# A change to a kernel

A Trainium2 kernel in raw Bass. Each change is traced through the code before it is run; then its result is given, and at the end why.

## The inputs

From the reference program:

~~~python
kernel_name = 'mk_adaln_d2_jaxref_r8_f7acf5'
~~~

The reference program's inputs, by name, type and shape:

~~~text
L0_attn_x: float32 [2, 1024, 256]
L0_attn_Wq: float32 [256, 256]
L0_attn_bq: float32 [256]
L0_attn_Wk: float32 [256, 256]
L0_attn_bk: float32 [256]
L0_attn_Wv: float32 [256, 256]
L0_attn_bv: float32 [256]
L0_ffn_gate_w: float32 [64, 256]
L0_ffn_gu_w: float32 [64, 128, 256]
L0_ffn_dp_w: float32 [64, 256, 64]
L0_ffn_sh_gate_w: float32 [64, 256]
L0_ffn_sh_up_w: float32 [64, 256]
L0_ffn_sh_down_w: float32 [256, 64]
L0_ffn_sh_gate1_w: float32 [1, 256]
L0_c: float32 [2, 256]
L0_wmod: float32 [256, 1536]
L1_attn_W_query: float32 [256, 256]
L1_attn_W_key: float32 [256, 256]
L1_attn_W_value: float32 [256, 256]
L1_attn_W_out: float32 [256, 256]
L1_attn_b_out: float32 [256]
L1_ffn_W_q: float32 [256, 128]
L1_ffn_keys: float32 [2, 64, 64]
L1_ffn_down_embed: float32 [512, 256]
L1_ffn_up_embed: float32 [512, 256]
L1_ffn_gate_w: float32 [256, 1024]
L1_ffn_up_w: float32 [256, 1024]
L1_ffn_down_w: float32 [1024, 256]
L1_c: float32 [2, 256]
L1_wmod: float32 [256, 1536]
~~~

## The kernel

This version passes the check below. Parts that the changes do not touch are left out, as marked.

~~~python
from contextlib import ExitStack
import concourse.bass as bass
from concourse import mybir
F32 = mybir.dt.float32
F32R = mybir.dt.float32r
BF16 = mybir.dt.bfloat16
U32 = mybir.dt.uint32
I32 = mybir.dt.int32
F16 = mybir.dt.float16
ALU = mybir.AluOpType
ACT = mybir.ActivationFunctionType
AX = mybir.AxisListType
P = 128
BATCH, SEQ, D = 2, 1024, 256
T = BATCH * SEQ
NT = T // P
TB = SEQ // P
KC = D // P
GW = 512
NG = T // GW
GB = SEQ // GW
EPS = 1e-5
E0, I0, TOPK = 64, 64, 8
SLOTS = (T * TOPK + E0 * (P - 1)) // P
UNITS0 = (SLOTS + 1) // 2
HEADS, HD = 16, 16
# ... lines 27 to 30 left out
SHIFT_A, SCALE_A, GATE_A, SHIFT_B, SCALE_B, GATE_B = range(6)
HQ = 4
MASKED = -1.0e30
REPLACED = -3.0e38
C_ID, C_MS, C_MT, C_N = 0, 128, 256, 384
# ... lines 36 to 43 left out
        self.sem, self.n = sem, 0
# ... lines 45 to 47 left out
def build(nc, a):
    ctx = ExitStack()
    held = []
    def sem(name):
        held.append(nc.alloc_semaphore(name=name))
        return held[-1]
# ... lines 54 to 59 left out
    with ctx:
# ... lines 61 to 64 left out
        ps = ctx.enter_context(nc.psum_tensor("ps", [P, 8, GW], F32))
        consts = sb(ctx, "consts", [P, C_N])
        cbf = sb(ctx, "cbf", [P, 384], BF16)
        x_tok = sb(ctx, "x_tok", [P, NT, D])
# ... lines 69 to 75 left out
        half = sb(ctx, "minus_half", [P, NT])
# ... lines 77 to 80 left out
        ident = consts[:, C_ID:C_ID + P]
        ident_b = cbf[:, 0:P]
        mask_s = cbf[:, P:2 * P]
# ... lines 84 to 113 left out
        def ln_modulate(layer, shift, scale, g, bank):
            for c in range(KC):
                last = nc.scalar.activation(h_t[:, c, g * GW:(g + 1) * GW], ps[:, bank + c, :], ACT.Identity,
                                            bias=mod_col(layer, shift, c, g // GB),
                                            scale=mod_col(layer, scale, c, g // GB))
            return last
        def high_h(layer, shift, scale, g, bank):
            for c in range(KC):
                last = nc.scalar.activation(h_hi[:, c, g * GW:(g + 1) * GW], ps[:, bank + c, :], ACT.Identity,
                                            bias=mod_col(layer, shift, c, g // GB),
                                            scale=mod_col(layer, scale, c, g // GB))
# ... lines 125 to 162 left out
        def ffn(tag, layer, pairs, w_ap, weighted, raw_in, homes, side=None, prepare=None, kept_out=None,
                ahead=None, tail=None, front=None, s_wst=None, spare=None):
            with ExitStack() as st:
# ... lines 166 to 195 left out
                with nc.Block() as block:
                    @block.sync
                    def _(sp):
                        def load(b, q, slot):
# ... lines 200 to 207 left out
                            if weighted:
                                if fixed and q == 0:
                                    sp.wait_ge(s_wst, 16 * GB * (b + 1))
# ... lines 211 to 215 left out
                                for e in range(2):
                                    row = wt_dram[bass.ds(rows_at[e], 1), b * SEQ:(b + 1) * SEQ]
                                    sp.dma_start(wbc[e * (P // 2):(e + 1) * (P // 2), slot, :],
                                                 row.to_broadcast([P // 2, SEQ])).then_inc(wb_in[slot], 16)
# ... lines 220 to 392 left out
                    def _(dve):
# ... lines 394 to 414 left out
                        def add_back(b):
                            for t in range(TB):
                                dve.wait_ge(s_tr, b * TB + t + 1)
                                nc.vector.tensor_tensor(x_tok[:, b * TB + t, :], ps[:, 4 + t % 4, 0:D],
                                                        x_tok[:, b * TB + t, :], ALU.add).then_inc(s_add, 1)
# ... lines 420 to 500 left out
        late = swap[:, 3 * KC * D:3 * KC * D + 2 * TB * TOPK + D]
        late_weight = late[:, 0:TB * TOPK].rearrange("p (t k) -> p t k", t=TB)
        late_slot = late[:, TB * TOPK:2 * TB * TOPK].bitcast(I32)
        late_gate = late[:, 2 * TB * TOPK:]
        with ExitStack() as st:
# ... lines 506 to 534 left out
            s_proj, s_pev_a, s_pev_d, s_cb = [sem(n) for n in ("a_proj", "a_pev_act", "a_pev_dve", "a_cb")]
# ... lines 536 to 540 left out
            with nc.Block() as block:
# ... lines 542 to 570 left out
                def _(act):
# ... lines 572 to 582 left out
                    for g in range(NG):
                        if g + 1 < NG:
                            modulate(g + 1)
                        for m in range(KC):
                            act.wait_ge(s_proj, 6 * g + m + 1)
# ... lines 588 to 590 left out
                def _(dve):
# ... lines 592 to 614 left out
                    for g in range(NG):
# ... lines 616 to 618 left out
                        for m in range(KC):
                            dve.wait_ge(s_proj, 6 * g + 2 + m + 1)
                            nc.vector.tensor_scalar(kt[:, m, g * GW:(g + 1) * GW], ps[:, 4 + m, :],
                                                    bqk[:, 1, m:m + 1], None, ALU.add).then_inc(s_pev_d, 1)
                        for m in range(2):
                            dve.wait_ge(s_proj, 6 * g + 4 + m + 1)
# ... lines 625 to 637 left out
                def _(pool):
                    nc.gpsimd.memset(half[:, :], -0.5).then_inc(s_half, 1)
# ... lines 640 to 650 left out
                def _(pe):
# ... lines 652 to 665 left out
                    for g in range(NG):
# ... lines 667 to 681 left out
                        for w in range(2):
                            for m in range(KC):
# ... lines 684 to 687 left out
                                last.then_inc(s_proj, 1)
                        for m in range(2):
# ... lines 690 to 700 left out
                            last.then_inc(s_proj, 1)
# ... lines 702 to 707 left out
            s_sc, s_mx, s_exp, s_pt, s_ptd, s_pta, s_av, s_out = [sem(n) for n in
# ... lines 709 to 781 left out
            s_ac, s_w1, s_wmod1, s_mod1, s_modf, s_modr = [sem(f"d_{n}") for n in ("sum", "w1", "wmod1", "mod1", "mod1_out", "mod1_ready")]
# ... lines 783 to 789 left out
            with nc.Block() as block:
# ... lines 791 to 824 left out
                def _(pe):
# ... lines 826 to 865 left out
                    def turned(g):
# ... lines 867 to 1004 left out
                def _(act):
# ... lines 1006 to 1014 left out
                    def exponentials(g):
                        act.wait_ge(s_exi, g + 1)
                        nc.scalar.activation(ex[:, 4 * g:4 * g + 4, :], ex[:, 4 * g:4 * g + 4, :], ACT.Exp)
                        nc.scalar.activation(esg[:, 4 * g:4 * g + 4], lg[:, 4 * g:4 * g + 4, E0], ACT.Exp,
                                             scale=-1.0).then_inc(s_exd, 1)
                    for t in range(NT + 1):
                        if t < NT:
                            n = (t % TB + 1) * P
                            act.wait_ge(s_mx, t + 1)
# ... lines 1024 to 1064 left out
                    def hits(t):
                        act.wait_ge(s_dist, t + 1)
                        nc.scalar.activation(op16[t % 3][:, KP:, :], op16[t % 3][:, KP:, :], ACT.Relu, bias=1.0,
                                             scale=-1.0).then_inc(s_opa, 1)
                    def shared_out(t):
                        act.wait_ge(s_shd_p, t + 1)
                        nc.scalar.activation(xn[:, t, :], ps[:, S_BANK0[t % 4], 0:D], ACT.Copy,
                                             scale=esg[:, t:t + 1]).then_inc(s_she, 1)
# ... lines 1073 to 1109 left out
                def _(dve):
# ... lines 1111 to 1148 left out
                    for t in range(NT + 1):
                        if t < NT:
# ... lines 1151 to 1155 left out
                            nc.vector.tensor_scalar(nmx[:, t:t + 1], mx[:, t:t + 1], -(D ** -0.5), None,
                                                    ALU.mult).then_inc(s_mx, 1)
# ... lines 1158 to 1288 left out
                    def guarded(part):
                        step = mod_link(dve)
                        dve.wait_ge(s_modf, 12 * part + 12)
# ... lines 1292 to 1318 left out
                    dve.wait_ge(s_early, GB)
# ... lines 1320 to 1384 left out
        rzb0 = sb(ctx, "rzb0", [P, KC, SEQ])
        wo = sb(ctx, "wo", [P, KC, D])
        bo = sb(ctx, "bo", [P, KC])
        s_wo = sem("f_wo")
        NU = BATCH * HEADS
        NV = NU // HQ
        KR = 6 * HD
        KM = KR + 3
        STORED = 16 * 2 * HQ
        s_last = [sem("f_last0"), sem("f_last1")]
        cx = raw[:, :, :].rearrange("p q n -> p (q n)")[:, 0:2 * SEQ].rearrange("p (a n) -> p a n", a=2)
        def store_last(engine, half, heads=range(HQ)):
            v, b, cols = NV - 1, BATCH - 1, slice(half * GW, (half + 1) * GW)
            for h in heads:
                u = (v * HQ + h) % HEADS
                at = slice((u % TB) * HD, (u % TB + 1) * HD)
                for dst, r in ((cxt, 32 * h), (zb, 32 * h + HD)):
                    engine.dma_start(dst[at, u // TB, b * SEQ + half * GW:b * SEQ + (half + 1) * GW].bitcast(F32),
                                 cx[r:r + HD, v % 2, cols]).then_inc(s_last[half], 16)
# ... lines 1404 to 1412 left out
        with ExitStack() as vst:
            vs = sb(vst, "v_ones", [P, NU, TB, 2 * HD])
            qk = sb(vst, "qk", [P, 2, 2 * HQ, SEQ], BF16)
            qk_t = h_t[:, :, :].bitcast(BF16).rearrange("p k (s h n) -> p (k s) h n", s=1, h=HQ)
            qs = [qk[:, 0, 0:HQ, :], qk[:, 0, HQ:, :], qk_t[:, 0]]
            ks = [qk[:, 1, 0:HQ, :], qk[:, 1, HQ:, :], qk_t[:, 1]]
# ... lines 1419 to 1422 left out
            causal = sb(vst, "causal", [P, SEQ])
            qk_in = [sem(f"f_qk{i}") for i in range(3)]
            s_sts = [sem(f"e_st{i}") for i in range(4)]
            def load_qk(sp, v):
                slot = v % 3
                rows = qk_dram.rearrange("w n (u d) t -> w n d u t", d=HD)
                for r, n in ((0, 3), (3, 2), (5, 1)):
                    for i in range(n):
                        at = slice(r + i, KR, 6)
                        sp.dma_start(qs[slot][at, :, :],
                                     rows[0, i, :, v * HQ:(v + 1) * HQ, :]).then_inc(qk_in[slot], 16)
                        sp.dma_start(ks[slot][at, :, :],
                                     rows[1, 3 - n, :, v * HQ:(v + 1) * HQ, :]).then_inc(qk_in[slot], 16)
            rest = rzb0[:, :, :].rearrange("p k (r n) -> p (k r) n", n=GW)
# ... lines 1437 to 1446 stand in the diff
                m, w = divmod(j % 4, 2)
                return GB + (j - NJ) // 4, w, m
            def projected(j):
                b, n = divmod(j, 4 * GB)
                m, n = divmod(n, 2 * GB)
                return b * GB + n // 2, n % 2, m
# ... lines 1453 to 1456 left out
            with ExitStack() as st:
                tiles = [(0, j) for j in range(4)] + [(1, j) for j in range(8)]
                NTI = len(tiles)
# ... lines 1460 to 1466 stand in the diff
                entries = []
                for v in range(NV + 1):
# ... lines 1469 to 1477 stand in the diff
                ahead = place[0, HQ * TB] + 1 + EARLY
                counted = [n for n, (v, i) in enumerate(entries) if not isinstance(i, tuple)] + [len(entries)]
                due = [counted[min(len(counted) - 1, ahead + (at * 3 + min(h, 2) + 1) * (HQ * TB + 1) // (3 * NTI)
                                   + min(LEAD, at * LEAD // NTI))] for at in range(NV * NTI) for h in range(HQ)]
                p_pre = xn[:, :, :].rearrange("p (r a) d -> p r (a d)", a=2)
                p_post = rzb0[:, :, :].rearrange("p k (r n) -> p (k r) n", n=GW)
                diagonal = [n for n, (g, j) in enumerate(tiles) if j >= 4 * g]
# ... lines 1485 to 1493 left out
                masked = sb(st, "masked", [P, 2, SEQ])
                s_si, s_mx, s_dch, s_mp, s_rows, s_st, s_exp, s_av, s_cx, s_fill, s_msk = [sem(f"f_{n}") for n in
# ... lines 1496 to 1499 left out
                for n, (v, i) in enumerate(entries):
# ... lines 1501 to 1503 left out
                    s_at.append(first)
                    s_wide = wide
                    taken = range(first, first + (2 if wide else 1))
                    s_free.append(max((s_used[p] for p in taken if s_used[p] is not None), default=None))
                    for p in taken:
# ... lines 1509 to 1523 stand in the diff
                def width(n):
                    g, j = tiles[n]
                    return (4 * g + 4 - max(4 * g, j)) * P
                with nc.Block() as block:
                    @block.sync
                    def _(sp):
                        def rows(v):
                            slot = v % 3
                            sp.wait_ge(s_mx, place[v, HQ * TB] + 1)
                            sp.dma_start(qs[slot][KR:KM, :, :].rearrange("p h (i q) -> p (h i) q", q=P),
                                         mrow[:, :]).then_inc(s_rows, 16)
                        def store(v):
                            b = v // (NV // BATCH)
                            sp.wait_ge(s_cx, 2 * (v + 1))
                            for h in range(HQ):
# ... lines 1539 to 1541 left out
                                for dst, r in ((cxt, 32 * h), (zb, 32 * h + HD)):
                                    sp.dma_start(dst[at, k, b * SEQ:(b + 1) * SEQ].bitcast(F32),
                                                 cx[r:r + HD, v % 2, :]).then_inc(s_cst[v % 2], 16)
                        def store_parts(j):
                            g, w, m = projected(j) if j < NJ else late_projected(j)
                            b, col = g // GB, (g % GB) * GW
                            sp.wait_ge(s_p3, j + 1)
                            sp.dma_start(qk_dram[w, :, b * D + m * P:b * D + (m + 1) * P, col:col + GW]
                                         .rearrange("n p c -> p n c"), parts[:, j % 4]).then_inc(s_sts[j % 4], 16)
                        for j in range(NJ):
# ... lines 1552 to 1557 left out
                        sp.wait_ge(s_proj, NJ)
                        rows(0)
                        sp.wait_ge(s_vp, TB // 2)
# ... lines 1561 to 1563 left out
                        for v in range(NV):
                            if v and v + 2 < NV and v + 2 != NV // BATCH:
                                sp.wait_ge(s_st, v * STEPS)
                                load_qk(sp, v + 2)
                            if v + 2 == NV // BATCH:
                                for j in range(NJ, 2 * NJ):
                                    store_parts(j)
                                for i in range(4):
                                    sp.wait_ge(s_sts[i], 16 * NG)
                                sp.wait_ge(s_st, v * STEPS)
# ... lines 1574 to 1581 stand in the diff
                                rows(v + 1)
                        sp.wait_ge(s_cx, 2 * NV - 1)
                        store_last(sp, 0)
                    @block.gpsimd
                    def _(pool):
                        fetched = [0]
                        def fetch(count):
# ... lines 1589 to 1602 stand in the diff
                                                    ALU.subtract).then_inc(s_p3, 1)
                        fetch(5)
                        for j in range(NJ):
                            pool.wait_ge(s_p2, j + 1)
                            if j >= 4:
                                pool.wait_ge(s_sts[j % 4], 16 * (j // 4))
                            nc.gpsimd.tensor_tensor(part3[:, j % 4, :], rest[:, j % 4, :], part2[:, j % 4, :],
                                                    ALU.subtract).then_inc(s_p3, 1)
# ... lines 1611 to 1623 stand in the diff
                                pool.wait_ge(s_exp, (at + 1) * HQ)
                                here = p_tiles(at)[:, :, 0:P]
# ... lines 1626 to 1644 stand in the diff
                    @block.tensor
                    def _(pe):
                        def max_item(v, n):
                            at = place[v, n]
                            bank = row_bank(at)
                            if at == 0:
                                pe.wait_ge(s_h, GB - 1)
                                pe.wait_ge(s_v, NT // BATCH // 2)
                            if s_free[at] is not None:
                                pe.wait_ge(s_mx, s_free[at] + 1)
# ... lines 1655 to 1657 left out
                            if n == HQ * TB:
                                pe.wait_ge(s_mp, v + 1)
                                nc.tensor.transpose(ps[0:3 * HQ * TB, bank, 0:64].bitcast(BF16), mparts[:, :],
                                                    ident_b).then_inc(s_si, 1)
# ... lines 1662 to 1664 left out
                            h, i = divmod(n, TB)
                            k = (i + 1) * P
                            for lo in range(0, k, GW):
                                wd = min(GW, k - lo)
                                out = ps[:, bank + lo // GW, 0:wd]
                                last = nc.tensor.matmul(out, qs[v % 3][0:KR, h, i * P:(i + 1) * P],
                                                        ks[v % 3][0:KR, h, lo:lo + wd], start=True, stop=True)
                            last.then_inc(s_si, 1)
                        def st_tile(v, n, h):
                            g, j = tiles[n]
                            q0 = max(4 * g, j)
                            wd = width(n)
                            s = (v * NTI + n) * HQ + h
                            if n == 0 and h == 0:
# ... lines 1679 to 1688 stand in the diff
                            last = nc.tensor.matmul(out, ks[v % 3][0:KM, h, j * P:(j + 1) * P],
                                                    qs[v % 3][0:KM, h, q0 * P:q0 * P + wd], start=True, stop=True)
                            last.then_inc(s_st, 1)
                        def av_tiles(at):
                            v, n = divmod(at, NTI)
                            g, j = tiles[n]
                            off = (max(4 * g, j) - 4 * g) * P
                            if j == 0 and at:
                                pe.wait_ge(s_cx, 2 * v + g)
# ... lines 1698 to 1705 stand in the diff
                                pe.wait_ge(s_exp, (at + 1) * HQ)
                            for h in range(HQ):
                                last = nc.tensor.matmul(ps[32 * h:32 * h + 32, AV, off:GW], vs[:, v * HQ + h, j, :],
# ... lines 1709 to 1713 left out
                        def product(j, k):
# ... lines 1715 to 1721 left out
                            if k == KC - 1:
                                ins.then_inc(s_proj, 1)
                        def valued(t, banked):
                            if banked:
                                pe.wait_ge(s_rest, banked)
                            for k in range(KC):
                                last = nc.tensor.matmul(v_psum(t), h_t[:, k, t * P:(t + 1) * P],
                                                        wqkv1[:, 2, k, :], start=k == 0, stop=k == KC - 1)
# ... lines 1730 to 1743 stand in the diff
                            else:
                                for t in range(TB + 2 * which, TB + 2 * which + 2):
                                    for k in range(KC):
                                        last = nc.tensor.matmul(ps[:, bank, (t % 2) * D:(t % 2 + 1) * D],
                                                                late_h[:, k, t % 4 * P:(t % 4 + 1) * P],
                                                                wqkv1[:, 2, k, :], start=k == 0, stop=k == KC - 1)
                            last.then_inc(s_si, 1)
                        transposed(1)
                        for j in range(NJ):
                            for k in range(KC):
                                product(j, k)
# ... lines 1755 to 1757 left out
                        for n, e in enumerate(entries[0:ahead]):
                            max_item(*e)
                        for at in range(NV * NTI):
                            v, n = divmod(at, NTI)
                            for h in range(HQ):
                                st_tile(v, n, h)
                                for e in entries[done:due[at * HQ + h]]:
# ... lines 1765 to 1768 left out
                        for at in range(NV * NTI - LAG, NV * NTI):
                            av_tiles(at)
                    @block.scalar
                    def _(act):
                        def context(v, g):
                            act.wait_ge(s_av, v * NTI + (4 if g == 0 else NTI))
# ... lines 1775 to 1780 left out
                        def first(j):
                            act.wait_ge(s_proj, j + 1)
                            if j >= 4:
                                act.wait_ge(s_sts[j % 4], 16 * (j // 4))
                            nc.scalar.copy(part1[:, j % 4, :], ps[:, 2 + j % 4, :]).then_inc(s_p1, 1)
# ... lines 1786 to 1794 stand in the diff
                        def values_out(g):
                            for t in range(4 * g, 4 * g + 4):
                                act.wait_ge(s_vp, 2 * g + (t % 4) // 2 + 1)
                                nc.scalar.copy(v_tile(t), v_bank(t)).then_inc(s_v, 1)
                        modulate(1)
                        split(0)
# ... lines 1801 to 1806 stand in the diff
                            v, n = divmod(at, NTI)
                            w = width(n)
# ... lines 1809 to 1814 left out
                            for h in range(HQ):
                                s = at * HQ + h
# ... lines 1817 to 1822 stand in the diff
                        def maximum(v, n):
                            at = place[v, n]
# ... lines 1825 to 1831 stand in the diff
                                    dve.wait_ge(s_rows, 16 * v)
                                nc.vector.tensor_copy(mrow[:, :], ps[0:3 * HQ * TB, bank, 0:64].bitcast(BF16))\
                                    .then_inc(s_mx, 1)
# ... lines 1835 to 1837 left out
                            if at >= 2:
                                dve.wait_ge(s_mx, at - 1)
                            nc.vector.tensor_tensor_reduce(
                                masked[:, at % 2, 0:k], ps[:, bank:bank + (k + GW - 1) // GW, :]
                                .rearrange("p a n -> p (a n)")[:, 0:k],
                                causal[:, SEQ - k:SEQ], 1.0, REPLACED, ALU.add, ALU.max,
                                accum_out=hmax[:, v % 2, n:n + 1]).then_inc(s_mx, 1)
                        def minus_max(v):
                            m = hmax[:, v % 2, :]
                            part = [mparts[:, n * HQ * TB:(n + 1) * HQ * TB] for n in range(3)]
# ... lines 1848 to 1850 left out
                            dve.wait_ge(s_mx, place[v, HQ * TB - 1] + 1)
                            if v:
                                dve.wait_ge(s_si, place[v - 1, HQ * TB] + 1)
                            link(nc.vector.tensor_scalar(part[0], m, -1.0, None, ALU.mult), 0)
                            link(nc.vector.scalar_tensor_tensor(hrest[:, :], m, -1.0, part[0], ALU.mult, ALU.subtract), 1)
                            link(nc.vector.tensor_copy(part[1], hrest[:, :]), 2)
                            nc.vector.tensor_tensor(part[2], hrest[:, :], part[1], ALU.subtract).then_inc(s_mp, 1)
                        def remainder(j):
                            dve.wait_ge(s_p1, j + 1)
                            if j >= 4:
                                dve.wait_ge(s_p3, j - 3)
# ... lines 1862 to 1879 stand in the diff
                                dve.wait_ge(s_p3, NJ + 4)
                            for t in range(4 * g, 4 * g + 4):
# ... lines 1882 to 1888 stand in the diff
                            if kind == "product":
                                j = which
                                dve.wait_ge(s_sts[j % 4], 16 * (j // 4))
                                nc.vector.tensor_copy(part1[:, j % 4, :], ps[:, bank, :]).then_inc(s_late_p1, 1)
                                dve.wait_ge(s_late_p1, j - NJ + 1)
                                if j >= NJ + 2:
                                    dve.wait_ge(s_p3, j - 1)
                                return nc.vector.tensor_tensor(late_rest[:, j % 2, :], ps[:, bank, :],
                                                               part1[:, j % 4, :], ALU.subtract)
                            for t in range(TB + 2 * which, TB + 2 * which + 2):
# ... lines 1899 to 1916 stand in the diff
                            if n == HQ * TB - 1:
                                minus_max(v)
                        dve.wait_ge(s_st, (NV - 2) * STEPS)
                        for i in range(2):
                            dve.wait_ge(s_cst[i], STORED * (NV // BATCH // 2))
                        link = chain("f_norm", dve)
                        for g in range(GB):
                            normed(g, link)
                        for i in range(2):
                            dve.wait_ge(s_cst[i], STORED * (NV // 2 - 1))
                        for g in range(GB, NG):
                            normed(g, link, (0,))
                        dve.wait_ge(s_cst[0], STORED * (NV // 2))
                        dve.wait_ge(s_last[0], STORED)
                        normed(GB, link, (1,))
        with ExitStack() as keep:
# ... lines 1933 to 1945 left out
            with ExitStack() as mid:
# ... lines 1947 to 1971 left out
                eqs = [sb(mid, "eq", [P, NKEY, TOPK])[:, :, :],
                       wo[:, :, :].rearrange("p k n -> p (k n)").rearrange("p (n j) -> p n j", j=TOPK)]
# ... lines 1974 to 1993 left out
                def front_tensor(pe, u):
                    def projected(g, bank):
                        for m in range(KC):
                            for k in range(KC):
                                last = nc.tensor.matmul(ps[:, bank + m, :], wo[:, k, m * P:(m + 1) * P],
                                                        h_t[:, k, g * GW:(g + 1) * GW], start=k == 0, stop=k == KC - 1)
                        last.then_inc(s_o, 1)
                    def back(g, bank):
                        pe.wait_ge(s_gate, g + 1)
                        for i in range(2):
                            for t in range(2):
                                for c in range(KC):
                                    at = (2 * i + t) * P
                                    last = nc.tensor.transpose(ps[:, bank + i, t * D + c * P:t * D + (c + 1) * P],
                                                               out_t[:, g % 2, c, at:at + P], ident)
                            last.then_inc(s_tr, 1)
                    def turned(g, bank):
# ... lines 2011 to 2069 left out
                def front_scalar(act, u, weights):
                    def gated(g, bank):
# ... lines 2072 to 2074 left out
                        for m in range(KC):
                            last = nc.scalar.activation(out_t[:, g % 2, m, :], ps[:, bank + m, :], ACT.Identity,
                                                        bias=bg[:, m, g // GB:g // GB + 1],
                                                        scale=mod_col(1, GATE_A, m, g // GB))
# ... lines 2079 to 2111 left out
                def front_vector(dve, at):
# ... lines 2113 to 2129 left out
                    if at == 0:
# ... lines 2131 to 2141 left out
                        normed(GB + 1, link, (1,)).then_inc(s_cn, 1)
# ... lines 2143 to 2284 left out
            with ExitStack() as st:
# ... lines 2286 to 2313 left out
                with nc.Block() as block:
                    @block.sync
                    def _(sp):
                        for i in range(NP):
                            b, t = divmod(2 * i, TB)
                            sp.wait_ge(s_add, i + 1)
                            sp.dma_start(a["out"][b, t * P:(t + 2) * P, :].rearrange("(t p) d -> p t d", p=P),
                                         x_tok[:, 2 * i:2 * i + 2, :]).then_inc(s_store, 16)
# ... lines 2322 to 2356 left out
                    def _(dve):
# ... lines 2358 to 2364 left out
                        def masked(j):
# ... lines 2366 to 2391 left out
                        def add(i):
                            dve.wait_ge(s_tr, i + 1)
                            nc.vector.tensor_tensor(x_tok[:, 2 * i:2 * i + 2, :],
                                                    ps[:, back_bank(i), :].rearrange("p (t d) -> p t d", t=2),
                                                    x_tok[:, 2 * i:2 * i + 2, :], ALU.add).then_inc(s_add, 1)
# ... lines 2397 to 2429 left out
                    def _(pe):
# ... lines 2431 to 2487 left out
                        def back(i):
# ... lines 2489 to 2553 left out
    for half in range(2):
# ... lines 2555 to 2583 left out
~~~

## The check

Each version is built for the chip and then run in the instruction-level simulator with its race detector on. The run must end, and the outputs must be finite and agree with the reference within bounds. A version can fail by a data race, a semaphore race, a deadlock, NaN or inf, wrong values, a read of memory that it has not written, or a refusal by the build. The simulator fills memory that was never written with NaN and refuses most reads of bytes that still belong to an earlier tile.

## Change 1, to the kernel above

~~~diff
--- before.py
+++ after.py
@@ -1437,10 +1437,12 @@
             late_h = sb(vst, "late_h", [P, KC, GW])
             late_rows = sb(vst, "late_rows", [P, 4, D])
             late_rest = late_rows[:, :, :].rearrange("p (r a) d -> p r (a d)", a=2)
+            diags = [late_h[:, :, :].rearrange("p k (i n) -> p (k i) n", n=P),
+                     late_rows[:, :, :].rearrange("p t (i n) -> p (t i) n", n=P)]
             s_ln, s_lnt, s_h, s_proj, s_vp, s_p1, s_rest, s_p2, s_p3, s_v, s_ones = [sem(f"e_{n}") for n in
                 ("ln", "lnt", "h", "proj", "vproj", "p1", "rest", "p2", "p3", "v", "ones")]
             s_back = [sem(f"e_back{n}") for n in range(2)]
-            s_sum, s_late_p1, s_late_p2 = [sem(f"e_{n}") for n in ("sum", "late_p1", "late_p2")]
+            s_late_p1, s_late_p2, s_diag, s_summed = [sem(f"e_{n}") for n in ("late_p1", "late_p2", "diagonals", "summed")]
             NJ = 4 * GB
             back = vs[:, HEADS:].rearrange("p u t n -> p (u t n)").rearrange("p (s k d) -> p s k d", s=2, k=TOPK)
             def late_projected(j):
@@ -1460,7 +1462,8 @@
                 STEPS = NTI * HQ
                 LAG = 2
                 EARLY, LATE_ROWS, LEAD = 5, 3, 9
-                LATE_V, FIRST_LATE = NV // BATCH - 1, (2, 14)
+                SUM_AFTER = {(0, 0): 0, (0, 4): 1, (0, 18): 2, (1, 2): 3, (1, 15): 4, (1, 24): 5, (2, 9): 6, (2, 20): 7}
+                LATE_AFTER = {(2, 24 + i): (0, i) for i in range(8)} | {(3, 4 + i): (1, i) for i in range(8)}
                 late_items = [[("turned", GB + g, c) for c in range(KC)]
                               + [("product", j, None) for j in range(NJ + 4 * g, NJ + 4 * g + 4)]
                               + [("value", p, None) for p in range(2 * g, 2 * g + 2)] for g in range(GB)]
@@ -1469,9 +1472,11 @@
                     for n in range(HQ * TB):
                         if v < NV:
                             entries.append((v, n))
-                            if v == LATE_V:
-                                entries.extend((v, late_items[g][n - FIRST_LATE[g]]) for g in range(GB)
-                                               if 0 <= n - FIRST_LATE[g] < len(late_items[g]))
+                            if (v, n) in SUM_AFTER:
+                                entries.append(("late", ("sum", SUM_AFTER[v, n], None)))
+                            if (v, n) in LATE_AFTER:
+                                g, i = LATE_AFTER[v, n]
+                                entries.append(("late", late_items[g][i]))
                         if v and n == (LATE_ROWS if v > 1 else 0):
                             entries.append((v - 1, HQ * TB))
                 place = {e: n for n, e in enumerate(entries)}
@@ -1509,15 +1514,16 @@
                         s_used[p] = n
                 row_bank = lambda at: S_RING[s_at[at]]
                 ST, AV = 2, 5
-                FETCHED = {(0, 0): 2, (0, 1): 2, (0, 2): 2, (0, 3): 6, (0, 8): 2, (0, 9): 2, (0, 10): 2, (0, 11): 2,
-                           (1, 0): 2, (1, 1): 2, (1, 2): 2, (1, 3): 6}
-                LATE_POW = ((0, 3), (1, 10))
-                SUMMED = {(1, 6): 10, (1, 12): 11, (1, 20): 12, (2, 5): 13, (2, 18): 14, (2, 24): 15}
-                LATE_STATS = {(1, 14): GB, (2, 25): GB + 1}
-                LATE_ROWS_AT = {(1, 24): GB, (3, 12): GB + 1}
+                FETCHED = {(0, 0): 4, (0, 1): 3, (0, 2): 3, (0, 3): 8, (0, 8): 2, (0, 9): 2, (0, 10): 2, (0, 11): 4}
+                LATE_POW = ((0, 9), (1, 3))
+                LATE_STATS = {(1, 6): GB, (2, 21): GB + 1}
+                LATE_ROWS_AT = {(2, 22): GB, (3, 2): GB + 1}
+                DIAG_AT = {(0, n): (4 + i // 2, i % 2) for i, n in enumerate((0, 1, 2, 3, 5, 6, 8, 9))}
+                def late_place(kind, which, c=None):
+                    return place["late", (kind, which, c)] + 1
                 PARTED = {}
                 for j in range(NJ, 2 * NJ):
-                    index = place[LATE_V, ("product", j, None)]
+                    index = place["late", ("product", j, None)]
                     at = next(n for n, d in enumerate(due) if d > index) // HQ
                     PARTED.setdefault(divmod(next(n for n in range(at, NV * NTI) if n % NTI in diagonal), NTI),
                                       []).append(j)
@@ -1574,8 +1580,7 @@
                                 load_qk(sp, v + 2)
                             if v:
                                 store(v - 1)
-                            if v == NV // BATCH:
-                                sp.wait_ge(s_sum, TB)
+                            if v == 0:
                                 sp.dma_start(wo[:, :, :], a["wo1"].rearrange("(k p) n -> p k n", p=P)).then_inc(s_wo, 16)
                                 sp.dma_start(bo[:, :], a["bo1"]).then_inc(s_wo, 16)
                             if v + 1 < NV:
@@ -1589,14 +1594,14 @@
                             for n in range(fetched[0], fetched[0] + count):
                                 t, k = divmod(n, TOPK)
                                 if k == 0 and t >= 2:
-                                    pool.wait_ge(s_sum, t - 1)
+                                    pool.wait_ge(s_si, late_place("sum", t - 2))
                                 nc.gpsimd.indirect_dma_start(
                                     back[:, t % 2, k, :], None, y_dram,
                                     bass.IndirectOffsetOnAxis(ap=late_slot[:, n:n + 1].bitcast(U32), axis=0))\
                                     .then_inc(s_back[t % 2], 16)
                             fetched[0] += count
                         def late_parts(j):
-                            pool.wait_ge(s_mx, place[LATE_V, ("product", j, None)] + 1)
+                            pool.wait_ge(s_mx, late_place("product", j))
                             nc.gpsimd.tensor_copy(part2[:, j % 4, :], late_rest[:, j % 2, :]).then_inc(s_late_p2, 1)
                             pool.wait_ge(s_late_p2, j - NJ + 1)
                             nc.gpsimd.tensor_tensor(part3[:, j % 4, :], late_rest[:, j % 2, :], part2[:, j % 4, :],
@@ -1611,13 +1616,7 @@
                             fetch(1)
                         fetch(3)
                         nc.gpsimd.memset(vs[:, 0:HEADS, :, HD:], 1.0).then_inc(s_ones, 1)
-                        pool.wait_ge(s_p3, NJ)
-                        pool.wait_ge(s_ones, 1)
-                        nc.gpsimd.memset(ks[0][KR:KM, :, :], 1.0).then_inc(s_ones, 1)
-                        pool.wait_ge(s_ones, 2)
-                        pool.wait_ge(s_vp, TB // 2)
-                        pool.wait_ge(s_proj, NJ)
-                        fetch(2 * TOPK)
+                        fetch(2 * TOPK + 4)
                         for v in range(NV):
                             for n in diagonal:
                                 at = v * NTI + n
@@ -1626,19 +1625,14 @@
                                 nc.gpsimd.affine_select(here, here, pattern=[[0, HQ], [1, P]], base=0,
                                                         channel_multiplier=-1, compare_op=ALU.is_ge,
                                                         fill=0.0).then_inc(s_msk, 1)
-                                if v == 0 and n in diagonal[2:4]:
-                                    other = 1 + diagonal[2:4].index(n)
-                                    pool.wait_ge(s_msk, diagonal.index(n) + 1)
-                                    nc.gpsimd.memset(ks[other][KR:KM, :, :], 1.0).then_inc(s_fill, 1)
-                                    pool.wait_ge(s_fill, other)
                                 if (v, n) in FETCHED:
                                     fetch(FETCHED[v, n])
                                 if (v, n) == LATE_POW[0]:
                                     ln_pool(pool, 2, (GB,))
                                 if (v, n) == LATE_POW[1]:
                                     ln_pool(pool, 2, (GB + 1,))
-                                if (v, n) == (1, 11):
-                                    pool.wait_ge(s_sum, TB)
+                                if (v, n) == (1, 3):
+                                    pool.wait_ge(s_mx, late_place("sum", TB - 1))
                                     nc.gpsimd.memset(vs[:, HEADS:, :, HD:], 1.0).then_inc(s_ones, 1)
                                 for j in PARTED.get((v, n), ()):
                                     late_parts(j)
@@ -1679,10 +1673,11 @@
                                 pe.wait_ge(s_rows, 16 * (v + 1))
                             if s == 0:
                                 pe.wait_ge(s_rest, NJ)
-                                pe.wait_ge(s_ones, 2)
+                                pe.wait_ge(s_ones, 1)
+                                pe.wait_ge(s_fill, 1)
                                 pe.wait_ge(s_v, TB)
                             if s in (STEPS, 2 * STEPS):
-                                pe.wait_ge(s_fill, s // STEPS)
+                                pe.wait_ge(s_fill, s // STEPS + 1)
                             if s >= 3:
                                 pe.wait_ge(s_exp, s - 2)
                             out = ps[:, ST + s % 3, 0:wd]
@@ -1698,8 +1693,8 @@
                             if at == 0:
                                 pe.wait_ge(s_v, TB)
                             if at == NV // BATCH * NTI:
-                                pe.wait_ge(s_mx, place[LATE_V, ("value", TB // 2 - 1, None)] + 1)
-                                pe.wait_ge(s_ones, 3)
+                                pe.wait_ge(s_mx, late_place("value", TB // 2 - 1))
+                                pe.wait_ge(s_ones, 2)
                             if n in diagonal:
                                 pe.wait_ge(s_msk, v * len(diagonal) + diagonal.index(n) + 1)
                             else:
@@ -1730,14 +1725,20 @@
                             if t % 2:
                                 last.then_inc(s_vp, 1)
                         def late_item(bank, kind, which, c):
-                            if kind == "turned":
+                            if kind == "sum":
+                                pe.wait_ge(s_diag, 2 * which + 2)
+                                pe.wait_ge(s_back[which % 2], 16 * TOPK * (which // 2 + 1))
+                                for k in range(TOPK):
+                                    last = nc.tensor.matmul(ps[:, bank, 0:D], diags[which % 2][:, k, :],
+                                                            back[:, which % 2, k, :], start=k == 0, stop=k == TOPK - 1)
+                            elif kind == "turned":
                                 pe.wait_ge(s_ln, which - GB + 1)
                                 for i in range(4):
                                     last = nc.tensor.transpose(ps[:, bank, i * P:(i + 1) * P],
                                                                late_rows[:, i, c * P:(c + 1) * P], ident)
                             elif kind == "product":
                                 g, w, m = late_projected(which)
-                                pe.wait_ge(s_mx, place[LATE_V, ("turned", g, KC - 1)] + 1)
+                                pe.wait_ge(s_mx, late_place("turned", g, KC - 1))
                                 for k in range(KC):
                                     last = nc.tensor.matmul(ps[:, bank, :], wqkv1[:, w, k, m * P:(m + 1) * P],
                                                             late_h[:, k, :], start=k == 0, stop=k == KC - 1)
@@ -1786,9 +1787,18 @@
                         def second(j):
                             act.wait_ge(s_rest, j + 1)
                             nc.scalar.copy(part2[:, j % 4, :], rest[:, j % 4, :]).then_inc(s_p2, 1)
+                        def diagonals(n, half):
+                            if n >= 2 and half == 0:
+                                act.wait_ge(s_si, late_place("sum", n - 2))
+                            for k in range(4 * half, 4 * half + 4):
+                                last = nc.scalar.activation(diags[n % 2][:, k, :], ident, ACT.Copy,
+                                                            scale=late_weight[:, n, k:k + 1])
+                            last.then_inc(s_diag, 1)
                         def split(g):
                             for j in range(4 * g, 4 * g + 4):
                                 first(j)
+                                if j % 2:
+                                    diagonals(g, j // 2 % 2)
                                 if j % 4:
                                     second(j - 1)
                             second(4 * g + 3)
@@ -1801,6 +1811,9 @@
                         split(1)
                         for g in range(GB):
                             values_out(g)
+                        for n in range(2, 4):
+                            for part in range(2):
+                                diagonals(n, part)
                         nc.scalar.activation(unread[:, :], consts[:, 0:1], ACT.Exp)
                         act.wait_ge(s_p3, NJ)
                         for at in range(NV * NTI):
@@ -1817,6 +1830,8 @@
                                 act.wait_ge(s_st, s + 1)
                                 nc.scalar.activation(p_tile(at, h)[:, 0:w], ps[:, ST + s % 3, 0:w], ACT.Exp,
                                                      scale=HD ** -0.5).then_inc(s_exp, 1)
+                            if (v, n) in DIAG_AT:
+                                diagonals(*DIAG_AT[v, n])
                         context(NV - 1, 1)
                     @block.vector
                     def _(dve):
@@ -1825,7 +1840,7 @@
                             bank = row_bank(at)
                             dve.wait_ge(s_si, at + 1)
                             if isinstance(n, tuple):
-                                late_out(bank, *n).then_inc(s_mx, 1)
+                                late_out(at, bank, *n).then_inc(s_mx, 1)
                                 return
                             if n == HQ * TB:
                                 if v:
@@ -1862,18 +1877,6 @@
                             nc.vector.tensor_tensor(rest[:, j % 4, :], ps[:, 2 + j % 4, :], part1[:, j % 4, :],
                                                     ALU.subtract).then_inc(s_rest, 1)
                         e_link = chain("e_dve", dve)
-                        def summed(t):
-                            n = t - TB
-                            row = wo[:, n % 2, :]
-                            dve.wait_ge(s_back[n % 2], 16 * TOPK * (n // 2 + 1))
-                            e_link(nc.vector.tensor_scalar(row, back[:, n % 2, 0, :], late_weight[:, n, 0:1], None,
-                                                           ALU.mult))
-                            for k in range(1, TOPK):
-                                e_link(nc.vector.scalar_tensor_tensor(row, back[:, n % 2, k, :],
-                                                                      late_weight[:, n, k:k + 1], row,
-                                                                      ALU.mult, ALU.add))
-                            e_link(nc.vector.tensor_tensor(row, row, late_gate, ALU.mult))
-                            nc.vector.tensor_tensor(x_tok[:, t, :], x_tok[:, t, :], row, ALU.add).then_inc(s_sum, 1)
                         def normed_late(g):
                             dve.wait_ge(s_rstd, 2 * NG + g + 1)
                             if g > GB:
@@ -1882,7 +1885,15 @@
                                 last = nc.vector.tensor_scalar(late_rows[:, t % 4, :], x_tok[:, t, :], mv[:, t, 0:1],
                                                                rstd[:, t:t + 1], ALU.subtract, ALU.mult)
                             last.then_inc(s_ln, 1)
-                        def late_out(bank, kind, which, c):
+                        def late_out(at, bank, kind, which, c):
+                            if kind == "sum":
+                                t = TB + which
+                                if at >= 2:
+                                    dve.wait_ge(s_mx, at - 1)
+                                row = masked[:, at % 2, 0:D]
+                                nc.vector.tensor_tensor(row, ps[:, bank, 0:D], late_gate, ALU.mult).then_inc(s_summed, 1)
+                                dve.wait_ge(s_summed, which + 1)
+                                return nc.vector.tensor_tensor(x_tok[:, t, :], x_tok[:, t, :], row, ALU.add)
                             if kind == "turned":
                                 return nc.vector.tensor_scalar(late_h[:, c, :], ps[:, bank, :], mod_col(1, SCALE_A, c, which // GB),
                                                                mod_col(1, SHIFT_A, c, which // GB), ALU.mult, ALU.add)
@@ -1899,18 +1910,19 @@
                                 last = nc.vector.tensor_copy(v_tile(t), ps[:, bank, (t % 2) * D:(t % 2 + 1) * D]
                                                              .rearrange("p (h d) -> p h d", h=HEADS))
                             return last
+                        for n in range(2):
+                            nc.vector.memset(ks[n][KR:KM, :, :], 1.0).then_inc(s_fill, 1)
+                        nc.vector.memset(causal[:, 0:SEQ - P], 0.0)
+                        e_link(nc.vector.tensor_copy(causal[:, SEQ - P:SEQ], mask_s))
                         for j in range(NJ):
                             remainder(j)
-                        nc.vector.memset(causal[:, 0:SEQ - P], 0.0)
-                        e_link(nc.vector.tensor_copy(causal[:, SEQ - P:SEQ], mask_s))
-                        summed(TB)
-                        summed(TB + 1)
                         for v, n in entries:
                             maximum(v, n)
-                            if (v, n) in SUMMED:
-                                summed(SUMMED[v, n])
+                            if (v, n) == (1, 8):
+                                dve.wait_ge(s_vp, TB // 2)
+                                nc.vector.memset(ks[2][KR:KM, :, :], 1.0).then_inc(s_fill, 1)
                             if (v, n) in LATE_STATS:
-                                dve.wait_ge(s_sum, 4 * (LATE_STATS[v, n] - GB) + 4)
+                                dve.wait_ge(s_mx, late_place("sum", 4 * (LATE_STATS[v, n] - GB) + 3))
                                 ln_stats(LATE_STATS[v, n], e_link)
                             if (v, n) in LATE_ROWS_AT:
                                 normed_late(LATE_ROWS_AT[v, n])
~~~

### Trace

1. The diff, in order.
- `diags`: views of `late_h` and `late_rows`. `s_sum` goes; `s_diag` and `s_summed` come.
- `SUM_AFTER` and `LATE_AFTER` place the late entries; their key becomes `("late", item)`.
- `FETCHED`, `LATE_POW`, `LATE_STATS`, `LATE_ROWS_AT`, `DIAG_AT` and the index inside `PARTED` change.
- SP: `wo` and `bo` load at v == 0.
- Pool: fetch waits on `s_si`, the `ks` memsets and their waits leave, the fetch counts change, and the `vs` ones memset moves to (1,3).
- PE: `s_ones`/`s_fill` thresholds change, and "sum" matmuls are added.
- ACT: `diagonals`.
- DVE: "sum" in `late_out`, `ks` memsets, and the old `summed` removed.

2. Constants: TB=8, GB=2, NJ=8, HQ=4, NV=8, NTI=12. `diagonal` is 0..3 and 8..11. Each `late_items[g]` has 2 turned + 4 product + 2 value = 8 items, so `LATE_AFTER` covers all of them with unique keys.

3. Does the sum compute the same value? `diags` has 8 blocks of 128 in both buffers, each holding ident times one weight. Eight matmuls with `start=k == 0` accumulate weight times `back`, then DVE multiplies by `late_gate` and adds `x_tok`. The arithmetic agrees. `row = masked[:, at % 2, 0:D]` is guarded by `s_mx >= at - 1`, and its own write by `s_summed`.

4. Are `diags` overwritten too soon? `diagonals(n, 0)` for n >= 2 waits for sum n-2 on `s_si`. `normed_late(GB)` writes `late_rows` at (2,22), after sum 7 at (2,20). `late_h` is written by "turned" after (2,24), after sum 6. Closed.

5. Fetches: 5+8+3=16 if the loop fetches once per j, then 20 gives 36, and the table adds 4+3+3+8+2+2+2+4=28, total 64 = 8·8. The wait before t >= 2 is for sum t-2, whose matmuls have read that slot. Closed.

6. `s_fill`: DVE increments twice at the start and once at (1,8); PE waits 1, 2, 3 at s = 0, 48, 96. `ks[2]` lies over `h_t`: `s_vp >= 4` covers the value matmuls, and `remainder(7)` implies `s_proj` 8 through `s_p1`. Closed. `s_ones` now counts 1 then 2, as PE waits.

7. Entry numbering, for the progress check. v=0: 32 items and 3 sums, indices 0..34; (1,0)=35, (0,32)=36, so `ahead` = 36+1+5 = 42. Sum 3 is 39, sum 4 is 53, sum 5 is 63, (1,31)=70, (2,0)=71, (1,32)=75, sum 6 is 82, sum 7 is 94, (2,21)=95, (2,24)=98. Then items alternate: product 8 is 103, 9 is 105, 10 is 107, 11 is 109, (2,31)=112, value 1 is 113. v=3: (3,0)=114, (3,2)=116, (3,3)=117, (2,32)=118, (3,4)=119, `("turned", GB+1, 0)`=120, (3,5)=121.

8. Do the sums starve? Sums 0 to 3 are before `ahead`, hence before any `st_tile`. ACT produces diagonals 0 and 1 in `split`, then 2 and 3 after sums 0 and 1; Pool's first 36 fetches cover t=0..3. Sum 4 comes at tile 2, h=0, needing the fetch at (0,0) and `DIAG_AT` tile 1. Sum 7 comes at tile 13, needing the fetches of (0,11). These progress.

9. Does Pool at (1,3), tile 15, hang in `ln_pool(pool, 2, (GB + 1,))`? It needs the statistics DVE takes after entry (2,21), index 95. PE issues 95 when `due` is 96, at tile 13, h=1: 42 + 41·33//36 + 9 = 42+37+9 = 88, and `counted[88]`=96. Closed.

10. When does DVE rewrite `late_rows` for g = GB+1? After entry (3,2), index 116, `normed_late` runs with g > GB and so executes `dve.wait_ge(s_p3, NJ + 4)`, 12. `s_p3` reaches 12 only with Pool's `late_parts(11)`. Where is that?

11. `PARTED` for j=11: index 109, and the first `due` above 109 is wanted. `counted` skips late entries; entry 110 is (2,30), ordinary number 32+33+31=96. At tile 16, h=0: 42 + 49·33//36 + 9 = 42+44+9 = 95, giving 108. At h=1: 42+45+9 = 96, giving 110. So `at`=16. Then the first n >= 16 with n % 12 in `diagonal`: 16, 17, 18, 19 are 4, 5, 6, 7, not diagonal; 20 is 8. So `late_parts(11)` sits at tile 20, after `pool.wait_ge(s_exp, (at + 1) * HQ)` = 84. That needs all four `st_tile` matmuls of tile 20.

12. Does PE reach tile 20 without entry 120? (3,5) has ordinary number 98+6=104, so `counted[104]`=121. At tile 19, h=0: (57+0+1)·33//36 = 1914//36 = 53, plus 9, plus 42 = 104. Thus `due`=121, and right after `st_tile(1, 7, 0)` PE must issue entry 120, the "turned" item. Its line is `pe.wait_ge(s_ln, which - GB + 1)`, 2 for which = GB+1.

13. The second `s_ln` increment comes from `normed_late(GB + 1)`, which is held at `s_p3 >= 12`. Pool is at tile 20 waiting for `s_exp` 84, with `late_parts(11)` behind it. ACT cannot give exponential 84 without `s_st` 84. PE, one in-order stream, is stopped at step 77. The cycle is PE entry 120 → DVE after (3,2) → Pool tile 20 → ACT exponentials → PE tile 20.

14. Can another path break it? `s_p3` is incremented only by Pool, and `late_parts(11)` cannot move ahead of the tile-20 wait on the same queue. Product 10 escapes, because its first `due` above 107 is at tile 15, h=2 (`due` 108), a diagonal tile; only product 11 falls into the gap 4..7. If the bank ring stops PE earlier, at an entry needing the maximum of 117, the same cycle holds. No data race found earlier stands on this path.

15. Forecast: the new placement of late items makes a circular wait that follows from fixed indices on every schedule. It is met near tile 19, before any final output. A deadlock is expected.

Verdict before the run: it deadlocks (chance of passing: 4 in 100).

### Result

The version deadlocked.

~~~text
DeadlockException: Deadlock detected!
simulate(): machine quiescent with 24 timeline(s) still parked — deadlock:
  core 0 I-10145: parked on SemWait { wait: SyncWait { sync_type: semaphore, id: 139, ant_name: Some("f_exp"), wait_mode: sem_ge_imm, wait_value: Some(84), wait_reg: None }, receive_overhead_ns: 35 }
  core 0 I-10954: parked on SemWait { wait: SyncWait { sync_type: semaphore, id: 134, ant_name: Some("f_mx"), wait_mode: sem_ge_imm, wait_value: Some(118), wait_reg: None }, receive_overhead_ns: 12 }
  core 0 I-12736: parked on SemWait { wait: SyncWait { sync_type: semaphore, id: 138, ant_name: Some("f_st"), wait_mode: sem_ge_imm, wait_value: Some(78), wait_reg: None }, receive_overhead_ns: 8 }
[cut]
~~~

## Trying a fix

Steps 11 to 14 found this: f_exp 84 is Pool at tile 20 and f_st 78 is ACT; f_mx 118 matches the bank-ring stop step 14 allowed. The first late group must start one entry earlier, so `late_parts(11)` lands on tile 15.

~~~diff
--- before.py
+++ after.py
@@ -1464,5 +1464,5 @@
                 EARLY, LATE_ROWS, LEAD = 5, 3, 9
                 SUM_AFTER = {(0, 0): 0, (0, 4): 1, (0, 18): 2, (1, 2): 3, (1, 15): 4, (1, 24): 5, (2, 9): 6, (2, 20): 7}
-                LATE_AFTER = {(2, 24 + i): (0, i) for i in range(8)} | {(3, 4 + i): (1, i) for i in range(8)}
+                LATE_AFTER = {(2, 23 + i): (0, i) for i in range(8)} | {(3, 4 + i): (1, i) for i in range(8)}
                 late_items = [[("turned", GB + g, c) for c in range(KC)]
                               + [("product", j, None) for j in range(NJ + 4 * g, NJ + 4 * g + 4)]
~~~

Product 11 becomes entry 108; at tile 15, h=2, ordinary number 95 gives `due` 109, so its parts need only `s_exp` 64 and `s_p3` reaches 12 before (3,2). The first turned item still follows `normed_late(GB)` at (2,22). Products 12 to 15 get tiles 20 and 21, without a cycle. The later half, which the deadlock hid, may still hold a race or a wrong value. Chance of passing: 77 in 100.

The patched version passed the check.

The run confirms the moved placement in the simulator; a chip was not tried. The patch cures the cycle and keeps the change, but the next-diagonal search in `PARTED` leaves product 11 nothing to spare: one entry later is the placement that deadlocked. "must start one entry earlier" is too strong: by the counts, an earlier Pool tile for `late_parts(11)` would also do. "need only `s_exp` 64" is false: `late_parts(11)` also waits for `s_mx` 109 and `s_late_p2` 4.

## Why change 1 failed

Work that one engine awaits must not stand, in another engine's queue, behind a wait that needs the first engine to go on. The search in `PARTED` looks only forward to a diagonal tile and never compares it with `LATE_ROWS_AT`. Before the change product 11 followed (3,7), its first later `due` was at tile 21, itself diagonal, and the rows waited until (3,12). The cycle follows from fixed counts in the code, so a chip would hang too (not run).

The trace in hindsight. The forecast was right. Steps 10 to 13 decided it, with entry 109, tile 20, `s_exp` 84 and `s_p3` 12 all recounting correctly. Step 13 gives one link otherwise than the message does: it stops PE at the `s_ln` wait of entry 120, while PE likely parked at the bank ring, which step 14 had allowed for. Step 14 says that only product 11 falls into the gap 4..7, and that is false: product 12 is entry 124, its first larger `due` is 125 at tile 19, h=2, and it too is moved to tile 20. That does not change the forecast. The condition in step 5 ("if the loop fetches once per j") holds: `fetch(1)` is the last line in the body of Pool's `for j in range(NJ):`. The patched version leaves the sums, diagonals and fetches untouched, so its pass supports steps 3 to 6 and 8 in the simulator.

To carry over. When work on an in-order queue is rescheduled to the next tile of some kind, compute the tile actually chosen. Then check that its preceding wait does not need, directly or through other engines, an engine that is already waiting for that work.
